# A change to a kernel

A Trainium2 kernel in raw Bass. Each change is traced through the code before it is run; then its result is given, and at the end why.

## The inputs

The reference program's inputs, by name, type and shape:

~~~text
x: float32 [4, 512, 128]
ctx_1024: float32 [4, 154, 128]
mask_1x1xSxS2_if1: int32 [1, 1, 512, 154]
L0_attn_Win: float32 [128, 256]
L0_attn_bin_: float32 [256]
L0_attn_Bp: float32 [256, 16]
L0_attn_Cp: float32 [16, 256]
L0_attn_Dp: float32 [256]
L0_attn_Wout: float32 [256, 128]
L0_attn_bout: float32 [128]
L0_xattn_Wq: float32 [128, 128]
L0_xattn_bq: float32 [128]
L0_xattn_Wk: float32 [128, 128]
L0_xattn_bk: float32 [128]
L0_xattn_Wv: float32 [128, 128]
L0_xattn_bv: float32 [128]
L0_xattn_Wo: float32 [128, 128]
L0_xattn_bo: float32 [128]
L0_ffn_router_w: float32 [8, 128]
L0_ffn_router_b: float32 [8]
L0_ffn_temperature: float32 [1]
L0_ffn_wg: float32 [8, 128, 256]
L0_ffn_wp: float32 [8, 128, 256]
L0_ffn_wo: float32 [8, 256, 128]
~~~

## The kernel

This version passes the check below. Parts that the changes do not touch are left out, as marked.

~~~python
from contextlib import ExitStack
import concourse.bass as bass
from concourse import mybir
P = 128
F32 = mybir.dt.float32
F32R = mybir.dt.float32r
BF16 = mybir.dt.bfloat16
I32 = mybir.dt.int32
ALU = mybir.AluOpType
ACT = mybir.ActivationFunctionType
AX = mybir.AxisListType
LN_EPS = 1e-5
DECAY = 0.9
ROUTE_EPS = 1e-8
TEMP_MIN = 0.1
SIGMOID_MAX = float(2 ** 60)
SINKHORN_ITERS = 3
MASKED = -float(2 ** 100)
def build_decoder(nc, x, ctx_seq, mask, Win, bin_, Bp, Cp, Dp, Wout, bout, Wq, bq, Wk, bk, Wv, bv,
                  Wo, bo, router_w, router_b, temperature, wg, wp, wo, out):
    NB, S, D = x.shape
    KEYS = ctx_seq.shape[1]
    INNER, STATE = Bp.shape
    E, _, FF = wg.shape
    H = 16
    DK = D // H
    T = S // P
    HI = INNER // P
    HF = FF // P
    K0 = P
    K1 = KEYS - K0
    Q = 32
    G = H // 4
    KPAD = K0 + Q
    PARTS = 3
    STACK = PARTS * PARTS * DK
    MROW = STACK
    DEEP = MROW + PARTS
    VC = Q
    QSCALE = float(DK) ** -0.5
    NBUF = 8
    LNS = ("mix", "att", "ffn")
    GB = 2
    GROUPS = NB // GB
    assert D == P and S == T * P and K1 <= Q and H * DK == D
    with ExitStack() as ctx:
        def sb(name, shape, dt=F32):
            return ctx.enter_context(nc.sbuf_tensor(name, shape, dt))
        def sem(name):
            return ctx.enter_context(nc.semaphore(name))
        def bank(name):
            return ctx.enter_context(nc.psum_tensor(name, [P, 512], F32))
        ident = sb("ident", [P, P])
        decay = sb("decay", [P, S])
        ident_bf = sb("ident_bf", [P, P], BF16)
        win = [sb("win_hi", [P, INNER], F32R), sb("win_lo", [P, INNER], F32R)]
        wscan = [sb("wscan_hi", [P, HI, D], F32R), sb("wscan_lo", [P, HI, D], F32R)]
        wskip = [sb("wskip_hi", [P, HI, D], F32R), sb("wskip_lo", [P, HI, D], F32R)]
        bp_sb = sb("bp_sb", [P, HI, STATE])
        cp_sb = sb("cp_sb", [STATE, INNER])
        bcprod = sb("bcprod", [P, HI, STATE])
        bc = sb("bc", [P, HI])
        dp_sb = sb("dp_sb", [P, HI])
# ... lines 64 to 71 left out
        rw_raw = sb("rw_raw", [E, D])
# ... lines 73 to 84 left out
        ctx_in = sb("ctx_in", [P, NB, 2, D])
        ln = {k: {"stats": sb(k + "_stats", [P, T, 6]), "mv": sb(k + "_mv", [P, T, 2]), "veps": sb(k + "_veps", [P, T]),
                  "rstd": sb(k + "_rstd", [P, T]), "nmean": sb(k + "_nmean", [P, T]),
                  "shift": sb(k + "_shift", [P, T])} for k in LNS}
        xn = sb("xn", [P, T, D])
# ... lines 90 to 98 left out
        k_stack = [sb("k_stack%d" % i, [DEEP, H, KPAD], BF16) for i in range(2)]
        sig = sb("sig", [P, HI, S])
        xi_f = sb("xi_f", [P, HI, S])
        xi = [sb("xi_hi", [P, HI, S], F32R), sb("xi_lo", [P, HI, S], F32R)]
# ... lines 103 to 129 left out
        q_stack = [sb("q_stack%d" % i, [DEEP, H, S], BF16) for i in range(2)]
        setup_f = ctxg[:, :, :].rearrange("p h n -> p (h n)")
        win_raw = setup_f[:, 0:INNER]
        wout_raw, wscan_f, wskip_f = (
            setup_f[:, INNER + i * HI * D:INNER + (i + 1) * HI * D].rearrange("p (h d) -> p h d", h=HI)
            for i in range(3))
# ... lines 136 to 140 left out
        pT, pA, pB, pS0, pS1, pS2, pC, pG = (bank(n) for n in ("pT", "pA", "pB", "pS0", "pS1", "pS2", "pC", "pG"))
        pAB = [pA, pB]
        pS = [pS0, pS1, pS2]
        KCOL, VCOL, RCOL = slice(0, KEYS), slice(2 * P, 3 * P), slice(3 * P, 4 * P)
# ... lines 145 to 149 left out
        k_scr = [nc.dram_tensor("k_scr%d" % b, [PARTS, DK, H, KPAD], BF16, kind="Internal").ap() for b in range(NB)]
        q_scr = [nc.dram_tensor("q_scr%d" % b, [PARTS, DK, H, S], BF16, kind="Internal").ap() for b in range(NB)]
# ... lines 152 to 157 left out
             "w_split", "expert_split", "mask_bias", "mask_transposed", "mask_copied", "neghalf_ready",
             "small_transposed", "rw_hi", "proj_transposed", "proj_hi", "proj_split", "win_hi", "win_split",
             "mix_weights", "key_rows_of_ones", "segments_ready"))
        s_x = [sem("x_in_ready%d" % b) for b in range(NB)]
        (s_ctx, s_ctxT, s_chi, s_clo, s_vps, s_ksplit, s_v, s_kscr, s_kst) = (
            sem(n) for n in ("ctx_in_ready", "ctx_transposed", "ctx_hi", "ctx_lo",
                             "kv_product", "k_split", "v_ready", "k_parts_in_dram", "k_stack_ready"))
        s_stat, s_mv, s_veps, s_rstd, s_xn, s_tT, s_hi, s_lo = (
            {k: sem(k + "_" + n) for k in LNS}
            for n in ("ln_stats", "ln_mean_var", "ln_var_eps", "ln_rstd", "ln_done", "act_transposed",
                      "act_hi_ready", "act_lo_ready"))
        s_nmean, s_shift = ({k: sem(k + "_" + n) for k in ("mix", "att")} for n in ("neg_mean", "ln_shift"))
        s_cnT, s_cnhi, s_cnlo = (sem(n) for n in ("attn_transposed", "attn_hi_ready", "attn_lo_ready"))
        (s_win, s_eneg, s_eplus, s_lnp, s_sig, s_xi, s_xihi, s_xilo, s_mix, s_scan, s_mixT, s_mixtr, s_x1, s_x1b) = (
            sem(n) for n in ("win_product", "exp_neg_ready", "one_plus_exp", "log_ready", "sigmoid_ready", "xi_ready", "xi_hi", "xi_lo",
                             "mix_product", "scan_done", "mix_ready", "mix_transposed", "x1_ready", "x1_bias"))
# ... lines 174 to 186 left out
        def at(b):
            return bass.ds(b, 1)
        def q_bank(b):
            return pA if b > 0 else pS2
        def score_bank(b, k):
            return pS[((NSA + NSB) * b + k) % len(pS)]
        def tokens_view(ps):
            return ps[:, 0:T * GB * E].rearrange("p (t b e) -> p t b e", t=T, b=GB)
        def f32(ap):
            return ap.bitcast(F32)
        def three_pass(eng, out_ap, lhs_hi, lhs_lo, rhs_hi, rhs_lo, start=True, stop=True):
            eng.matmul(out_ap, lhs_hi, rhs_hi, start=start, stop=False, skip_group_check=True)
            eng.matmul(out_ap, lhs_hi, rhs_lo, start=False, stop=False, skip_group_check=True)
            return eng.matmul(out_ap, lhs_lo, rhs_hi, start=False, stop=stop, skip_group_check=True)
        SA_UNITS = [(qt, hs) for qt in range(T) for hs in
                    ([0, 1, 2], [3, 4, 5], [6, 7, 8], [9, 10, 11], [12, 13], [14, 15])]
        NSA = len(SA_UNITS)
        SB_UNITS = [(g, j) for g in range(G) for j in (None, 0, 1, 2, 3)]
        NSB = len(SB_UNITS)
        AHEAD = 2
        WO_FIRST = (NSB * (NB - 1) + NSB - 5) % NBUF * S // (HF * D)
        N_SMALL = 5
        EXPERT_STEP = 2
        EXPERT_STEPS = 2 * E // EXPERT_STEP
        EXPERTS_AT = [17, 18, 19, 20, 21, 22, 23, 24]
        BUSY_FROM = 6
        LAST_AT = [3, 3, 6, 6]
        QUERIES_AT = [0, 4, 4, 4, 7, 7, 8, 9, 10, 11, 11, 11]
        KV_AT = [15, 15, 17, 25, 26, 26, 26, 27]
        MIX_AT = [0, 0, 5, 9, 9, 9, 13, 13, 13, 13, 14, 14, 15, 15, 16, 15, 15, 16, 16,
                  19, 22, 24, 26, 27, 27, 28, 28]
        POST_AT = [12, 12, 14, 25, 26, 26, 26, 29, 33, 33, 33, 30]
        GROUP_AT = [6, 6, 9, 9]
        LEFT_STEPS = [1, 1, 3, 2, 3, 3, 3] + SINKHORN_ITERS * [2, 2, 2, 2, 2] + [1, 1, 1, 1]
        ROUTER_AT = ([34, 35, 36, 37, 38, 39, 40, 41, 42, 44, 45],
                     [0, 0, 1, 1, 2, 5, 5, 5, 7, 10, 10, 10, 11, 11, 12, 15, 15, 15, 17, 20, 20, 30, 32, 34])
        TM_STEPS = 4
        EM_STEPS = 3
        ROUTE_STEPS = 12
        TM_PER = SINKHORN_ITERS * TM_STEPS + 1
        EM_PER = SINKHORN_ITERS * EM_STEPS
        def mix_in(b):
            return [("norm_stats", b, "mix"), ("norm_scale", b, "mix"), ("norm", b, "mix"), ("norm_T", b, "mix"),
                    ("hi", b, "mix"), ("lo", b, "mix"), ("win", b, 0), ("exp_neg", b, 0), ("exp_neg", b, 1),
                    ("one_plus", b, 0), ("one_plus", b, 1), ("sigmoid", b, 0), ("sigmoid", b, 1), ("xi", b, 0),
                    ("xi", b, 1), ("xi_hi", b, 0), ("xi_lo", b, 0), ("xi_hi", b, 1), ("xi_lo", b, 1)]
        def mix_out(b):
            return [("mix_product", b, 0), ("mix_product", b, 1), ("scan", b, 0), ("mix_T", b, 0), ("x1", b, 0),
                    ("norm_stats", b, "att"), ("norm_scale", b, "att"), ("x1_bias", b, 0)]
        def queries(b):
            return [("norm", b, "att"), ("norm_T", b, "att"), ("hi", b, "att"), ("lo", b, "att"),
                    ("q_product", b, 0)] + [("q_split", b, n) for n in range(5)] + [
                ("q_park", b, 0), ("q_fetch", b, 0)]
        def keys_values(b):
            return [("ctx_T", b, 0), ("ctx_hi", b, 0), ("ctx_lo", b, 0), ("kv_product", b, 0), ("k_split", b, 0),
                    ("k_park", b, 0), ("k_fetch", b, 0), ("values", b, 0)]
        def last_group(b):
            return [("weigh", b, G - 1), ("copy_group", b, G - 1), ("by_token", b, G - 1), ("attn_norm", b, G - 1)]
        def router(grp):
            steps = [("logits", grp, 0)]
            for it in range(SINKHORN_ITERS):
                steps += [(name, grp, it) for name in
                          ("expert_max", "expert_exp", "expert_sum", "expert_ln", "expert_log", "to_experts",
                           "token_max", "token_exp", "token_log", "to_tokens")]
            return steps + [("gate_exp", grp, 0), ("gates", grp, 0), ("gates", grp, 1), ("gates", grp, 2)]
        def post(b):
            return [("attn_T", b, 0), ("attn_hi", b, 0), ("attn_lo", b, 0), ("out_product", b, 0), ("x2", b, 0),
                    ("norm_stats", b, "ffn"), ("norm_scale", b, "ffn"), ("norm", b, "ffn"), ("norm_T", b, "ffn"),
                    ("hi", b, "ffn"), ("lo", b, "ffn"), ("residual", b, 0)]
        first = mix_in(0)
        WIN = first.index(("win", 0, 0))
        second = mix_in(1)
        WIN1 = WIN + 1
        STEPS = (first[:1] + [("setup_win", 0, 0)] + first[1:2] + [("ones", 0, 0)] + first[2:WIN + 1]
                 + [("setup_proj", 0, 0), ("ctx_T", 0, 0)] + first[WIN + 1:] + [("setup_mix", 0, 0)]
                 + keys_values(0)[1:] + mix_out(0)[:2] + second[:2] + mix_out(0)[2:3] + [("setup_mask", 0, 0)]
                 + mix_out(0)[3:5] + second[2:4] + mix_out(0)[5:] + second[4:WIN1] + queries(0)[:4]
                 + second[WIN1:WIN1 + 2] + queries(0)[4:] + [("load_experts", 0, 0)] + second[WIN1 + 2:] + mix_out(1))
        for b in range(NB):
            slots = [[] for _ in range(NSA + NSB + 3)]
            for u in range(NSA):
# ... lines 268 to 273 left out
            for u in range(NSB):
                slots[B0 + u].append(("scores", b, u))
            def place(steps, at_slots):
                for step, slot in zip(steps, at_slots, strict=True):
                    slots[slot].append(step)
            if b > 0:
                place(last_group(b - 1), LAST_AT)
            if b == 0:
                place([("split_experts", 0, n) for n in range(EXPERT_STEPS)], EXPERTS_AT)
            if b + 1 < NB:
                place(queries(b + 1), QUERIES_AT)
            if b > 0:
                place(post(b - 1), POST_AT)
            if b + 1 < NB:
                place(keys_values(b + 1), KV_AT)
            if b + 2 < NB:
                place(mix_in(b + 2) + mix_out(b + 2), MIX_AT)
            if b == NB - 2:
                place(router(0)[:len(ROUTER_AT[0])], ROUTER_AT[0])
            elif b == NB - 1:
# ... lines 294 to 311 left out
        def _(sp):
            sp.dma_start(res[:, 0, :, :], x[0].rearrange("(t p) d -> p t d", p=P)).then_inc(s_x[0], 16)
            sp.dma_start(win_raw, Win).then_inc(s_wwin, 16)
            sp.dma_start(bin_sb[:, :], bin_.rearrange("(h p) -> p h", p=P),
                         allow_slow_non_contiguous=True).then_inc(s_wwin, 16)
            sp.dma_start(ctx_in[:, :, 0, :], ctx_seq[:, 0:K0, :].rearrange("b k d -> k b d")).then_inc(s_ctx, 16)
            sp.dma_start(ctx_in[0:K1, :, 1, :], ctx_seq[:, K0:KEYS, :].rearrange("b k d -> k b d")).then_inc(s_ctx, 16)
            for n, w in enumerate((Wq, Wk, Wv, Wo)):
                sp.dma_start(proj_raw[:, n, :], w).then_inc(s_wproj, 16)
            sp.dma_start(bk_sb[:, :], bk.rearrange("(p o) -> p o", o=1)).then_inc(s_wproj, 16)
            sp.dma_start(bv_row[:, :], bv.partition_broadcast(P)).then_inc(s_wproj, 16)
            sp.dma_start(wout_raw, Wout.rearrange("(h p) d -> p h d", p=P)).then_inc(s_wmix, 16)
            sp.dma_start(cp_sb[:, :], Cp).then_inc(s_wmix, 16)
            sp.dma_start(bp_sb[:, :, :], Bp.rearrange("(h p) n -> p h n", p=P)).then_inc(s_wmix, 16)
            sp.dma_start(dp_sb[:, :], Dp.rearrange("(h p) -> p h", p=P),
                         allow_slow_non_contiguous=True).then_inc(s_wmix, 16)
            sp.dma_start(rw_raw[:, :], router_w).then_inc(s_wmix, 16)
            sp.dma_start(bout_sb[:, :], bout.rearrange("(p o) -> p o", o=1)).then_inc(s_wsmall, 16)
            sp.dma_start(bq_sb[:, :], bq.rearrange("(p o) -> p o", o=1)).then_inc(s_wsmall, 16)
            sp.dma_start(bo_row[:, :], bo.partition_broadcast(P)).then_inc(s_wsmall, 16)
# ... lines 332 to 335 left out
            for step, b, n in STEPS:
                if step == "load_experts":
                    for i in range(2, NB):
                        sp.dma_start(res[:, i, :, :], x[i].rearrange("(t p) d -> p t d", p=P)).then_inc(s_x[i], 16)
                    sp.wait_ge(s_qst, 16 * PARTS)
                    sp.dma_start(wgp_raw[:, 0, :, :], wg.rearrange("e d f -> d e f")).then_inc(s_wgp, 16)
                    sp.dma_start(wgp_raw[:, 1, :, :], wp.rearrange("e d f -> d e f")).then_inc(s_wgp, 16)
                elif step == "k_park":
                    sp.wait_ge(s_ksplit, 5 * b + 5)
                    sp.wait_ge(s_kones, 10)
                    for a in range(PARTS):
                        sp.dma_start(k_scr[b][a].rearrange("d h n -> h d n"), k_parts[:, a, :]).then_inc(s_kscr, 16)
                elif step == "k_fetch":
                    if b > 0:
                        sp.wait_ge(s_kst, 16 * PARTS * PARTS * b)
                    sp.wait_ge(s_kscr, 16 * PARTS * (b + 1))
                    if b >= 2:
                        sp.wait_ge(s_sb, NSB * (b - 1))
                    for a in range(PARTS):
                        for p_ in range(PARTS):
                            r0 = (a * PARTS + p_) * DK
                            sp.dma_start(k_stack[b % 2][r0:r0 + DK, :, :], k_scr[b][a]).then_inc(s_kst, 16)
                elif step == "q_park":
                    sp.wait_ge(s_qsplit, 5 * b + 5)
                    for p_ in range(PARTS):
                        sp.dma_start(q_scr[b][p_].rearrange("d h n -> h d n"), q_parts[:, p_, :]).then_inc(s_qscr, 16)
                elif step == "q_fetch":
                    if b > 0:
                        sp.wait_ge(s_qst, 16 * PARTS * b)
                    sp.wait_ge(s_qscr, 16 * PARTS * (b + 1))
                    if b >= 2:
                        sp.wait_ge(s_sb, NSB * (b - 1))
                    for a in range(PARTS):
                        rows = slice(a * PARTS * DK, (a + 1) * PARTS * DK)
                        sp.dma_start(q_stack[b % 2][rows, :, :], q_scr[b].rearrange("p d h n -> (p d) h n")
                                     ).then_inc(s_qst, 16)
            sp.wait_ge(s_pv, G * NB - 1)
            sp.dma_start(wo_sb[:, 0:WO_FIRST, :, :], wo[0:WO_FIRST].rearrange("e (h p) d -> p e h d", p=P)
                         ).then_inc(s_wo, 16)
# ... lines 375 to 382 left out
        def _(pool):
# ... lines 384 to 394 left out
            for step, b, n in STEPS:
# ... lines 396 to 412 left out
                elif step == "norm_scale":
                    pool.wait_ge(s_mv[n], T * (b + 1))
                    pool.tensor_scalar(ln[n]["veps"][:, :], ln[n]["mv"][:, :, 1], LN_EPS, None, ALU.add
                                       ).then_inc(s_veps[n], 1)
                    pool.wait_ge(s_veps[n], b + 1)
                    pool.tensor_tensor(ln[n]["rstd"][:, :], ln[n]["veps"][:, :], neghalf[:, :], ALU.pow
                                       ).then_inc(s_rstd[n], 1)
                    if n != "ffn":
                        pool.tensor_scalar(ln[n]["nmean"][:, :], ln[n]["mv"][:, :, 0], -1.0, None, ALU.mult
                                           ).then_inc(s_nmean[n], 1)
                        pool.wait_ge(s_rstd[n], b + 1)
                        pool.wait_ge(s_nmean[n], b + 1)
                        pool.tensor_tensor(ln[n]["shift"][:, :], ln[n]["nmean"][:, :], ln[n]["rstd"][:, :], ALU.mult
                                           ).then_inc(s_shift[n], 1)
                elif step == "xi_lo":
                    pool.wait_ge(s_xihi, HI * b + n + 1)
                    pool.tensor_tensor(xi[1][:, n, :], xi_f[:, n, :], f32(xi[0][:, n, :]), ALU.subtract
                                       ).then_inc(s_xilo, 1)
# ... lines 431 to 438 left out
        def _(act):
# ... lines 440 to 444 left out
            def relu_of(b, i):
                N = E * HF
                act.wait_ge(s_gp, N * b + i + 1)
                act.wait_ge(s_hid, AHEAD + N * b + i - 1)
                act.activation(relu[:, i % 2, :], pGate[i % 2][:, :], ACT.Relu).then_inc(s_relu, 1)
            for step, b, n in STEPS:
# ... lines 451 to 457 left out
                elif step == "setup_mix":
                    act.wait_ge(s_cpT, 1)
                    act.copy(rwT[0][:, :], pC[:, HI * STATE:HI * STATE + E]).then_inc(s_rwhi, 1)
                elif step == "setup_mask":
                    for n, dst in enumerate((mbiasT, mbiasT_rem)):
                        act.wait_ge(s_maskT, n + 1)
                        act.copy(dst[:, :], (pG_bf, pC_bf)[n][:, 0:S]).then_inc(s_maskTc, 1)
                elif step == "split_experts":
                    act.wait_ge(s_wgp, 32)
# ... lines 467 to 472 left out
                    act.copy(cT[0][:, :], pT[:, 0:KEYS])
                    act.copy(cR[0][:, :, 0:K1], pT[:, K0:KEYS].unsqueeze(1).broadcast_to([P, 4, K1])
                             ).then_inc(s_chi, 1)
                elif step == "norm" and n != "ffn":
                    act.wait_ge(s_shift[n], b + 1)
                    if n == "att":
                        act.wait_ge(s_tT["mix"], b + 1 if b > 0 else 2)
                    elif b == 1:
                        act.wait_ge(s_tT["mix"], 1)
                    elif b > 1:
                        act.wait_ge(s_tT["att"], b)
                    src = x1[:, :, :] if n == "att" else res[:, b, :, :]
                    for t in range(T):
                        act.activation(xn[:, t, :], src[:, t, :], ACT.Identity, scale=ln[n]["rstd"][:, t:t + 1],
                                       bias=ln[n]["shift"][:, t:t + 1]).then_inc(s_xn[n], 1)
                elif step == "hi":
                    act.wait_ge(s_tT[n], b + 1)
# ... lines 490 to 552 left out
            N = E * HF
# ... lines 554 to 557 left out
        def _(dve):
# ... lines 559 to 563 left out
            def split3(src, parts, done, at, steps=range(4)):
                for n in steps:
                    dve.wait_ge(done, at + n)
                    if n in (0, 2):
                        last = dve.tensor_copy(parts(n // 2), src)
                    elif n == 1:
                        last = dve.tensor_tensor(src, src, parts(0), ALU.subtract)
                    else:
                        last = dve.tensor_tensor(parts(2), src, parts(1), ALU.subtract)
                    last.then_inc(done, 1)
            def normed(b, kind):
                return {"mix": res[:, b, :, :], "att": x1[:, :, :], "ffn": x2[:, :, :]}[kind]
            dve.sem_inc(s_hid, AHEAD)
            dve.sem_inc(s_acc, AHEAD)
            def hidden(b, i):
                done = E * HF * b + i
                dve.wait_ge(s_relu, AHEAD + done + 1)
                dve.wait_ge(s_up, done + 1)
                dve.wait_ge(s_down, AHEAD + done - 1)
                dve.tensor_tensor(hid[:, i % 2, :], relu[:, i % 2, :], pUp[i % 2][:, :], ALU.mult).then_inc(s_hid, 1)
            def gated_sum(b, e):
                if isinstance(b, int) and e == 0:
                    dve.wait_ge(s_res, b + 1)
                dve.wait_ge(s_down, AHEAD + E * HF * b + HF * (e + 1))
                if e > 0:
                    dve.wait_ge(s_acc, AHEAD + T * (E * b + e))
                for t in range(T):
                    row = res[:, at(b), t, :].rearrange("p o d -> p (o d)")
                    dve.scalar_tensor_tensor(out=row, in0=pO[:, t * D:(t + 1) * D], scalar=w_gate[:, t, at(b), e],
                                             in1=row, op0=ALU.mult, op1=ALU.add).then_inc(s_acc, 1)
            def wide(col):
                return col.unsqueeze(3).broadcast_to([P, T, GB, E])
            def gates(grp, part):
                def of(name):
                    return route[name][:, grp, :, :, :]
                def flat(name):
                    return of(name).rearrange("p t b e -> p (t b e)")
                def col(name):
                    return rcol[name][:, grp, :, :]
                def step(n, ins):
                    ins.then_inc(s_route, 1)
                    dve.wait_ge(s_route, ROUTE_STEPS * grp + n)
# ... lines 606 to 610 left out
                    step(4, dve.tensor_tensor(of("norm"), of("gate"), wide(col("left")), ALU.mult))
# ... lines 612 to 632 left out
            for step, b, n in STEPS:
# ... lines 634 to 640 left out
                elif step == "setup_mix":
                    dve.wait_ge(s_rwhi, 1)
                    dve.wait_ge(s_wmix, 16 * 5)
                    dve.tensor_tensor(rwT[1][:, :], pC[:, HI * STATE:HI * STATE + E], f32(rwT[0][:, :]),
                                      ALU.subtract)
                    dve.tensor_tensor(bcprod[:, :, :], bp_sb[:, :, :],
                                      pC[:, 0:HI * STATE].rearrange("p (h n) -> p h n", h=HI), ALU.mult
                                      ).then_inc(s_bc, 1)
                    dve.wait_ge(s_bc, 1)
                    dve.tensor_reduce(bc[:, :], bcprod[:, :, :], AX.X, ALU.add).then_inc(s_bc, 1)
                    for h in range(HI):
                        dve.tensor_scalar(wskip_f[:, h, :], wout_raw[:, h, :], dp_sb[:, h:h + 1], None, ALU.mult)
                    dve.wait_ge(s_bc, 2)
                    for h in range(HI):
                        last = dve.tensor_scalar(wscan_f[:, h, :], wout_raw[:, h, :], bc[:, h:h + 1], None, ALU.mult)
                    last.then_inc(s_bc, 1)
                    dve.wait_ge(s_bc, 3)
                    dve.tensor_copy(wskip[0][:, :, :], wskip_f)
                    dve.tensor_copy(wscan[0][:, :, :], wscan_f).then_inc(s_bc, 1)
                    dve.wait_ge(s_bc, 4)
# ... lines 661 to 700 left out
                elif step == "norm_stats":
# ... lines 702 to 705 left out
                    for t in range(T):
                        dve.bn_stats(ln[n]["stats"][:, t, :], normed(b, n)[:, t, :]).then_inc(s_stat[n], 1)
                    for t in range(T):
                        dve.wait_ge(s_stat[n], T * b + t + 1)
                        dve.bn_aggr(ln[n]["mv"][:, t, :], ln[n]["stats"][:, t, :]).then_inc(s_mv[n], 1)
                elif step == "norm" and n == "ffn":
                    dve.wait_ge(s_rstd[n], b + 1)
                    for t in range(T):
                        dve.tensor_scalar(xn_post[:, t, :], x2[:, t, :], ln[n]["mv"][:, t, 0:1],
                                          ln[n]["rstd"][:, t:t + 1], ALU.subtract, ALU.mult).then_inc(s_xn[n], 1)
                elif step == "lo":
                    dve.wait_ge(s_hi[n], b + 1)
# ... lines 718 to 810 left out
                    dve.tensor_scalar(route["norm"][:, b, :, :, :], logit[:, b, :, :, :], rtemp[:, 0:1], None,
                                      ALU.mult).then_inc(s_tm, 1)
# ... lines 813 to 855 left out
        def _(pe):
            pe.wait_ge(s_ident, 1)
            def transposes(dst, src):
                for t in range(T):
                    last = pe.transpose(dst[:, t * P:(t + 1) * P], src(t), ident[:, :])
                return last
            def bank_free(b, k):
                before = (NSA + NSB) * b + k - len(pS)
                if before >= 0:
                    row, k = divmod(before, NSA + NSB)
                    if k < NSA:
                        pe.wait_ge(s_red, NSA * row + k + 1)
                    else:
                        pe.wait_ge(s_exp, NSB * row + k - NSA + 1)
            pe.sem_inc(s_down, AHEAD)
            def up(b, i):
                N = E * HF
                e, hf = divmod(i, HF)
                cols = slice(hf * P, (hf + 1) * P)
                x3_b = [half[:, at(b), :].rearrange("p o n -> p (o n)") for half in x3]
                pe.wait_ge(s_relu, AHEAD + N * b + i - 1)
                three_pass(pe, pGate[i % 2][:, :], wgp[0][:, 0, e, cols], wgp[1][:, 0, e, cols], x3_b[0], x3_b[1]
                           ).then_inc(s_gp, 1)
                pe.wait_ge(s_hid, AHEAD + N * b + i - 1)
                three_pass(pe, pUp[i % 2][:, :], wgp[0][:, 1, e, cols], wgp[1][:, 1, e, cols], x3_b[0], x3_b[1]
                           ).then_inc(s_up, 1)
            def down(b, i):
                N = E * HF
                e, hf = divmod(i, HF)
                pe.wait_ge(s_hid, AHEAD + N * b + i + 1)
                if hf == 0:
                    pe.wait_ge(s_acc, AHEAD + T * (E * b + e))
                for t in range(T):
                    toks = slice(t * P, (t + 1) * P)
                    last = pe.matmul(pO[:, toks], hid[:, i % 2, toks], wo_sb[:, e, hf, :],
                                     start=(hf == 0 and t == 0), stop=(hf == HF - 1), skip_group_check=True)
                last.then_inc(s_down, 1)
            for step, b, n in STEPS:
# ... lines 894 to 898 left out
                elif step == "setup_mix":
                    pe.wait_ge(s_wmix, 16 * 5)
                    for h in range(HI):
                        pe.transpose(pC[:, h * STATE:(h + 1) * STATE], cp_sb[:, h * P:(h + 1) * P],
                                     ident[0:STATE, 0:STATE])
                    pe.transpose(pC[:, HI * STATE:HI * STATE + E], rw_raw[:, :], ident[0:E, 0:E]).then_inc(s_cpT, 1)
                elif step == "setup_mask":
                    pe.wait_ge(s_identb, 1)
                    pe.wait_ge(s_maskb, 1)
                    pe.wait_ge(s_v, 1)
# ... lines 909 to 926 left out
                elif step == "kv_product":
# ... lines 928 to 939 left out
                    three_pass(pe, pG[:, RCOL], flat[0], flat[1], proj[0][:, 2, :], proj[1][:, 2, :],
                               start=False).then_inc(s_vps, 1)
                elif step == "norm_T":
                    pe.wait_ge(s_xn[n], T * (b + 1))
                    if n == "ffn":
                        pe.wait_ge(s_cnlo, b + 1)
                        if b + 2 < NB:
                            pe.wait_ge(s_v, b + 3)
                        transposes(pG, lambda t: xn_post[:, t, :]).then_inc(s_tT[n], 1)
                    else:
                        if n == "mix" and b == 1:
                            pe.wait_ge(s_x1, 1)
                        elif n == "mix" and b > 1:
                            pe.wait_ge(s_lo["att"], b)
                        elif n == "att":
                            pe.wait_ge(s_x1, b + 1)
                            pe.wait_ge(s_lo["mix"], b + 1 if b > 0 else 2)
                        transposes(pT, lambda t: xn[:, t, :]).then_inc(s_tT[n], 1)
                elif step == "win":
                    pe.wait_ge(s_hi["mix"], b + 1)
                    pe.wait_ge(s_lo["mix"], b + 1)
                    pe.wait_ge(s_winsplit, 1)
                    if b > 0:
# ... lines 963 to 969 left out
                elif step == "mix_product":
                    pe.wait_ge(s_mixw, 1)
                    w, dst = ((wscan, pA), (wskip, pB))[n]
                    for h in range(HI):
                        pe.wait_ge(s_xihi, HI * b + HI)
                        pe.wait_ge(s_xilo, HI * b + h + 1)
                        last = three_pass(pe, dst[:, :], w[0][:, h, :], w[1][:, h, :], xi[0][:, h, :],
                                          xi[1][:, h, :], start=(h == 0), stop=(h == HI - 1))
                    last.then_inc(s_mix, 1)
                elif step == "mix_T":
                    pe.wait_ge(s_mixT, b + 1)
# ... lines 981 to 989 left out
                elif step == "scores_max":
                    qt, hs = SA_UNITS[n]
                    if n == 0:
                        pe.wait_ge(s_maskTc, 2)
                        pe.wait_ge(s_kst, 16 * PARTS * PARTS * (b + 1))
                        pe.wait_ge(s_qst, 16 * PARTS * (b + 1))
                    bank_free(b, n)
                    dst = score_bank(b, n)
                    if n >= BUSY_FROM:
# ... lines 999 to 1110 left out
            N = E * HF
# ... lines 1112 to 1117 left out
_INS = ["x", "ctx_1024", "mask_1x1xSxS2_if1", "L0_attn_Win", "L0_attn_bin_", "L0_attn_Bp", "L0_attn_Cp", "L0_attn_Dp",
# ... lines 1119 to 1121 left out
_OUTS = [((4, 512, 128), "float32")]
def kernel(**inputs):
# ... lines 1124 to 1129 left out
    for name in _INS:
        a = _np.ascontiguousarray(inputs[name])
        arrays[f"in_{name}_dram"] = a
        args.append(nc.dram_tensor(f"in_{name}_dram", a.shape, _mybir.dt.from_np(a.dtype), kind="ExternalInput").ap())
    for i, (shape, dtype) in enumerate(_OUTS):
        dt = _mybir.dt.from_np(_np.dtype(dtype))
        args.append(nc.dram_tensor(f"out_{i}_dram", shape, dt, kind="ExternalOutput").ap())
# ... lines 1137 to 1141 left out
~~~

## The check

Each version is built for the chip and then run in the instruction-level simulator with its race detector on. The run must end, and the outputs must be finite and agree with the reference within bounds. A version can fail by a data race, a semaphore race, a deadlock, NaN or inf, wrong values, a read of memory that it has not written, or a refusal by the build. The simulator fills memory that was never written with NaN and refuses most reads of bytes that still belong to an earlier tile.

## Change 1, to the kernel above

~~~diff
--- before.py
+++ after.py
@@ -158,6 +158,7 @@
              "w_split", "expert_split", "mask_bias", "mask_transposed", "mask_copied", "neghalf_ready",
              "small_transposed", "rw_hi", "proj_transposed", "proj_hi", "proj_split", "win_hi", "win_split",
              "mix_weights", "key_rows_of_ones", "segments_ready"))
+        s_qfirst = [sem("first_q_stack_ready%d" % i) for i in range(3)]
         s_x = [sem("x_in_ready%d" % b) for b in range(NB)]
         (s_ctx, s_ctxT, s_chi, s_clo, s_vps, s_ksplit, s_v, s_kscr, s_kst) = (
             sem(n) for n in ("ctx_in_ready", "ctx_transposed", "ctx_hi", "ctx_lo",
@@ -198,8 +199,9 @@
             eng.matmul(out_ap, lhs_hi, rhs_hi, start=start, stop=False, skip_group_check=True)
             eng.matmul(out_ap, lhs_hi, rhs_lo, start=False, stop=False, skip_group_check=True)
             return eng.matmul(out_ap, lhs_lo, rhs_hi, start=False, stop=stop, skip_group_check=True)
-        SA_UNITS = [(qt, hs) for qt in range(T) for hs in
-                    ([0, 1, 2], [3, 4, 5], [6, 7, 8], [9, 10, 11], [12, 13], [14, 15])]
+        HEADS = [[0, 1, 2], [3, 4, 5], [6, 7, 8], [9, 10, 11], [12, 13], [14, 15]]
+        SA_UNITS = [(qt, hs) for hs in HEADS for qt in range(T)]
+        CHUNKS = [(0, 6), (6, 12), (12, 16)]
         NSA = len(SA_UNITS)
         SB_UNITS = [(g, j) for g in range(G) for j in (None, 0, 1, 2, 3)]
         NSB = len(SB_UNITS)
@@ -210,6 +212,11 @@
         EXPERT_STEPS = 2 * E // EXPERT_STEP
         EXPERTS_AT = [17, 18, 19, 20, 21, 22, 23, 24]
         BUSY_FROM = 6
+        SECOND_AT = [0, 1, 2, 4, 5, 5, 5, 6]
+        FIRST_QUERIES_AT = [6, 9, 9, 10, 11, 12, 13, 14, 15, 16, 16, 16]
+        FIRST_KV_AT = [18, 18, 20, 25, 26, 26, 26, 27]
+        FIRST_MIX_AT = [7, 7, 11, 13, 13, 14, 16, 16, 16, 17, 17, 18, 18, 19, 20, 20, 20, 21, 21,
+                        25, 26, 28, 31, 32, 32, 33, 33]
         LAST_AT = [3, 3, 6, 6]
         QUERIES_AT = [0, 4, 4, 4, 7, 7, 8, 9, 10, 11, 11, 11]
         KV_AT = [15, 15, 17, 25, 26, 26, 26, 27]
@@ -253,15 +260,12 @@
             return [("attn_T", b, 0), ("attn_hi", b, 0), ("attn_lo", b, 0), ("out_product", b, 0), ("x2", b, 0),
                     ("norm_stats", b, "ffn"), ("norm_scale", b, "ffn"), ("norm", b, "ffn"), ("norm_T", b, "ffn"),
                     ("hi", b, "ffn"), ("lo", b, "ffn"), ("residual", b, 0)]
-        first = mix_in(0)
-        WIN = first.index(("win", 0, 0))
-        second = mix_in(1)
-        WIN1 = WIN + 1
-        STEPS = (first[:1] + [("setup_win", 0, 0)] + first[1:2] + [("ones", 0, 0)] + first[2:WIN + 1]
-                 + [("setup_proj", 0, 0), ("ctx_T", 0, 0)] + first[WIN + 1:] + [("setup_mix", 0, 0)]
-                 + keys_values(0)[1:] + mix_out(0)[:2] + second[:2] + mix_out(0)[2:3] + [("setup_mask", 0, 0)]
-                 + mix_out(0)[3:5] + second[2:4] + mix_out(0)[5:] + second[4:WIN1] + queries(0)[:4]
-                 + second[WIN1:WIN1 + 2] + queries(0)[4:] + [("load_experts", 0, 0)] + second[WIN1 + 2:] + mix_out(1))
+        m0, o0, q0, kv0, m1 = mix_in(0), mix_out(0), queries(0), keys_values(0), mix_in(1)
+        WIN, XI = m0.index(("win", 0, 0)), m0.index(("xi", 0, 0))
+        STEPS = (m0[:1] + [("setup_win", 0, 0)] + m0[1:2] + [("ones", 0, 0)] + m0[2:3]
+                 + [("setup_mix", 0, 0), ("mix_weights", 0, 0)] + m0[3:WIN] + [("mix_weights", 0, 1)] + m0[WIN:]
+                 + [("setup_proj", 0, 0)] + kv0[:3] + o0[:2] + [("setup_mask", 0, 0)] + m1[:1] + o0[2:6] + kv0[3:5]
+                 + o0[6:] + q0[:4] + kv0[5:] + q0[4:] + [("mask_T", 0, 0)] + m1[1:] + [("load_experts", 0, 0)])
         for b in range(NB):
             slots = [[] for _ in range(NSA + NSB + 3)]
             for u in range(NSA):
@@ -276,18 +280,20 @@
             def place(steps, at_slots):
                 for step, slot in zip(steps, at_slots, strict=True):
                     slots[slot].append(step)
+            if b == 0:
+                place(mix_out(1), SECOND_AT)
             if b > 0:
                 place(last_group(b - 1), LAST_AT)
             if b == 0:
                 place([("split_experts", 0, n) for n in range(EXPERT_STEPS)], EXPERTS_AT)
             if b + 1 < NB:
-                place(queries(b + 1), QUERIES_AT)
+                place(queries(b + 1), FIRST_QUERIES_AT if b == 0 else QUERIES_AT)
             if b > 0:
                 place(post(b - 1), POST_AT)
             if b + 1 < NB:
-                place(keys_values(b + 1), KV_AT)
+                place(keys_values(b + 1), FIRST_KV_AT if b == 0 else KV_AT)
             if b + 2 < NB:
-                place(mix_in(b + 2) + mix_out(b + 2), MIX_AT)
+                place(mix_in(b + 2) + mix_out(b + 2), FIRST_MIX_AT if b == 0 else MIX_AT)
             if b == NB - 2:
                 place(router(0)[:len(ROUTER_AT[0])], ROUTER_AT[0])
             elif b == NB - 1:
@@ -314,18 +320,18 @@
             sp.dma_start(win_raw, Win).then_inc(s_wwin, 16)
             sp.dma_start(bin_sb[:, :], bin_.rearrange("(h p) -> p h", p=P),
                          allow_slow_non_contiguous=True).then_inc(s_wwin, 16)
-            sp.dma_start(ctx_in[:, :, 0, :], ctx_seq[:, 0:K0, :].rearrange("b k d -> k b d")).then_inc(s_ctx, 16)
-            sp.dma_start(ctx_in[0:K1, :, 1, :], ctx_seq[:, K0:KEYS, :].rearrange("b k d -> k b d")).then_inc(s_ctx, 16)
+            sp.dma_start(cp_sb[:, :], Cp).then_inc(s_wmix, 16)
+            sp.dma_start(bp_sb[:, :, :], Bp.rearrange("(h p) n -> p h n", p=P)).then_inc(s_wmix, 16)
+            sp.dma_start(dp_sb[:, :], Dp.rearrange("(h p) -> p h", p=P),
+                         allow_slow_non_contiguous=True).then_inc(s_wmix, 16)
+            sp.dma_start(wout_raw, Wout.rearrange("(h p) d -> p h d", p=P)).then_inc(s_wmix, 16)
+            sp.dma_start(rw_raw[:, :], router_w).then_inc(s_wmix, 16)
             for n, w in enumerate((Wq, Wk, Wv, Wo)):
                 sp.dma_start(proj_raw[:, n, :], w).then_inc(s_wproj, 16)
             sp.dma_start(bk_sb[:, :], bk.rearrange("(p o) -> p o", o=1)).then_inc(s_wproj, 16)
             sp.dma_start(bv_row[:, :], bv.partition_broadcast(P)).then_inc(s_wproj, 16)
-            sp.dma_start(wout_raw, Wout.rearrange("(h p) d -> p h d", p=P)).then_inc(s_wmix, 16)
-            sp.dma_start(cp_sb[:, :], Cp).then_inc(s_wmix, 16)
-            sp.dma_start(bp_sb[:, :, :], Bp.rearrange("(h p) n -> p h n", p=P)).then_inc(s_wmix, 16)
-            sp.dma_start(dp_sb[:, :], Dp.rearrange("(h p) -> p h", p=P),
-                         allow_slow_non_contiguous=True).then_inc(s_wmix, 16)
-            sp.dma_start(rw_raw[:, :], router_w).then_inc(s_wmix, 16)
+            sp.dma_start(ctx_in[:, :, 0, :], ctx_seq[:, 0:K0, :].rearrange("b k d -> k b d")).then_inc(s_ctx, 16)
+            sp.dma_start(ctx_in[0:K1, :, 1, :], ctx_seq[:, K0:KEYS, :].rearrange("b k d -> k b d")).then_inc(s_ctx, 16)
             sp.dma_start(bout_sb[:, :], bout.rearrange("(p o) -> p o", o=1)).then_inc(s_wsmall, 16)
             sp.dma_start(bq_sb[:, :], bq.rearrange("(p o) -> p o", o=1)).then_inc(s_wsmall, 16)
             sp.dma_start(bo_row[:, :], bo.partition_broadcast(P)).then_inc(s_wsmall, 16)
@@ -337,7 +343,8 @@
                 if step == "load_experts":
                     for i in range(2, NB):
                         sp.dma_start(res[:, i, :, :], x[i].rearrange("(t p) d -> p t d", p=P)).then_inc(s_x[i], 16)
-                    sp.wait_ge(s_qst, 16 * PARTS)
+                    for chunk in s_qfirst:
+                        sp.wait_ge(chunk, 16 * PARTS)
                     sp.dma_start(wgp_raw[:, 0, :, :], wg.rearrange("e d f -> d e f")).then_inc(s_wgp, 16)
                     sp.dma_start(wgp_raw[:, 1, :, :], wp.rearrange("e d f -> d e f")).then_inc(s_wgp, 16)
                 elif step == "k_park":
@@ -347,28 +354,32 @@
                         sp.dma_start(k_scr[b][a].rearrange("d h n -> h d n"), k_parts[:, a, :]).then_inc(s_kscr, 16)
                 elif step == "k_fetch":
                     if b > 0:
-                        sp.wait_ge(s_kst, 16 * PARTS * PARTS * b)
+                        sp.wait_ge(s_kst, 16 * PARTS * b)
                     sp.wait_ge(s_kscr, 16 * PARTS * (b + 1))
                     if b >= 2:
                         sp.wait_ge(s_sb, NSB * (b - 1))
                     for a in range(PARTS):
-                        for p_ in range(PARTS):
-                            r0 = (a * PARTS + p_) * DK
-                            sp.dma_start(k_stack[b % 2][r0:r0 + DK, :, :], k_scr[b][a]).then_inc(s_kst, 16)
+                        rows = k_stack[b % 2][a * PARTS * DK:(a + 1) * PARTS * DK, :, :]
+                        sp.dma_start(rows.rearrange("(p d) h n -> p d (h n)", p=PARTS),
+                                     k_scr[b][a].rearrange("d h n -> d (h n)").unsqueeze(0).broadcast_to(
+                                         [PARTS, DK, H * KPAD])).then_inc(s_kst, 16)
                 elif step == "q_park":
                     sp.wait_ge(s_qsplit, 5 * b + 5)
                     for p_ in range(PARTS):
                         sp.dma_start(q_scr[b][p_].rearrange("d h n -> h d n"), q_parts[:, p_, :]).then_inc(s_qscr, 16)
                 elif step == "q_fetch":
-                    if b > 0:
-                        sp.wait_ge(s_qst, 16 * PARTS * b)
+                    if b > 1:
+                        sp.wait_ge(s_qst, 16 * PARTS * (b - 1))
                     sp.wait_ge(s_qscr, 16 * PARTS * (b + 1))
                     if b >= 2:
                         sp.wait_ge(s_sb, NSB * (b - 1))
-                    for a in range(PARTS):
-                        rows = slice(a * PARTS * DK, (a + 1) * PARTS * DK)
-                        sp.dma_start(q_stack[b % 2][rows, :, :], q_scr[b].rearrange("p d h n -> (p d) h n")
-                                     ).then_inc(s_qst, 16)
+                    pieces = [(0, H)] if b > 0 else CHUNKS
+                    for i, (h0, h1) in enumerate(pieces):
+                        for a in range(PARTS):
+                            rows = slice(a * PARTS * DK, (a + 1) * PARTS * DK)
+                            sp.dma_start(q_stack[b % 2][rows, h0:h1, :],
+                                         q_scr[b][:, :, h0:h1, :].rearrange("p d h n -> (p d) h n")
+                                         ).then_inc(s_qst if b > 0 else s_qfirst[i], 16)
             sp.wait_ge(s_pv, G * NB - 1)
             sp.dma_start(wo_sb[:, 0:WO_FIRST, :, :], wo[0:WO_FIRST].rearrange("e (h p) d -> p e h d", p=P)
                          ).then_inc(s_wo, 16)
@@ -417,11 +428,11 @@
                     pool.wait_ge(s_veps[n], b + 1)
                     pool.tensor_tensor(ln[n]["rstd"][:, :], ln[n]["veps"][:, :], neghalf[:, :], ALU.pow
                                        ).then_inc(s_rstd[n], 1)
-                    if n != "ffn":
+                    if n != "ffn" and b > 0:
                         pool.tensor_scalar(ln[n]["nmean"][:, :], ln[n]["mv"][:, :, 0], -1.0, None, ALU.mult
                                            ).then_inc(s_nmean[n], 1)
                         pool.wait_ge(s_rstd[n], b + 1)
-                        pool.wait_ge(s_nmean[n], b + 1)
+                        pool.wait_ge(s_nmean[n], b)
                         pool.tensor_tensor(ln[n]["shift"][:, :], ln[n]["nmean"][:, :], ln[n]["rstd"][:, :], ALU.mult
                                            ).then_inc(s_shift[n], 1)
                 elif step == "xi_lo":
@@ -458,7 +469,7 @@
                 elif step == "setup_mix":
                     act.wait_ge(s_cpT, 1)
                     act.copy(rwT[0][:, :], pC[:, HI * STATE:HI * STATE + E]).then_inc(s_rwhi, 1)
-                elif step == "setup_mask":
+                elif step == "mask_T":
                     for n, dst in enumerate((mbiasT, mbiasT_rem)):
                         act.wait_ge(s_maskT, n + 1)
                         act.copy(dst[:, :], (pG_bf, pC_bf)[n][:, 0:S]).then_inc(s_maskTc, 1)
@@ -473,13 +484,11 @@
                     act.copy(cT[0][:, :], pT[:, 0:KEYS])
                     act.copy(cR[0][:, :, 0:K1], pT[:, K0:KEYS].unsqueeze(1).broadcast_to([P, 4, K1])
                              ).then_inc(s_chi, 1)
-                elif step == "norm" and n != "ffn":
-                    act.wait_ge(s_shift[n], b + 1)
+                elif step == "norm" and n != "ffn" and b > 0:
+                    act.wait_ge(s_shift[n], b)
                     if n == "att":
-                        act.wait_ge(s_tT["mix"], b + 1 if b > 0 else 2)
-                    elif b == 1:
-                        act.wait_ge(s_tT["mix"], 1)
-                    elif b > 1:
+                        act.wait_ge(s_tT["mix"], b + 1)
+                    else:
                         act.wait_ge(s_tT["att"], b)
                     src = x1[:, :, :] if n == "att" else res[:, b, :, :]
                     for t in range(T):
@@ -646,6 +655,7 @@
                     dve.tensor_tensor(bcprod[:, :, :], bp_sb[:, :, :],
                                       pC[:, 0:HI * STATE].rearrange("p (h n) -> p h n", h=HI), ALU.mult
                                       ).then_inc(s_bc, 1)
+                elif step == "mix_weights" and n == 0:
                     dve.wait_ge(s_bc, 1)
                     dve.tensor_reduce(bc[:, :], bcprod[:, :, :], AX.X, ALU.add).then_inc(s_bc, 1)
                     for h in range(HI):
@@ -654,6 +664,7 @@
                     for h in range(HI):
                         last = dve.tensor_scalar(wscan_f[:, h, :], wout_raw[:, h, :], bc[:, h:h + 1], None, ALU.mult)
                     last.then_inc(s_bc, 1)
+                elif step == "mix_weights":
                     dve.wait_ge(s_bc, 3)
                     dve.tensor_copy(wskip[0][:, :, :], wskip_f)
                     dve.tensor_copy(wscan[0][:, :, :], wscan_f).then_inc(s_bc, 1)
@@ -708,6 +719,13 @@
                     for t in range(T):
                         dve.wait_ge(s_stat[n], T * b + t + 1)
                         dve.bn_aggr(ln[n]["mv"][:, t, :], ln[n]["stats"][:, t, :]).then_inc(s_mv[n], 1)
+                elif step == "norm" and n != "ffn" and b == 0:
+                    dve.wait_ge(s_rstd[n], 1)
+                    if n == "att":
+                        dve.wait_ge(s_tT["mix"], 1)
+                    for t in range(T):
+                        dve.tensor_scalar(xn[:, t, :], normed(b, n)[:, t, :], ln[n]["mv"][:, t, 0:1],
+                                          ln[n]["rstd"][:, t:t + 1], ALU.subtract, ALU.mult).then_inc(s_xn[n], 1)
                 elif step == "norm" and n == "ffn":
                     dve.wait_ge(s_rstd[n], b + 1)
                     for t in range(T):
@@ -902,7 +920,7 @@
                         pe.transpose(pC[:, h * STATE:(h + 1) * STATE], cp_sb[:, h * P:(h + 1) * P],
                                      ident[0:STATE, 0:STATE])
                     pe.transpose(pC[:, HI * STATE:HI * STATE + E], rw_raw[:, :], ident[0:E, 0:E]).then_inc(s_cpT, 1)
-                elif step == "setup_mask":
+                elif step == "mask_T":
                     pe.wait_ge(s_identb, 1)
                     pe.wait_ge(s_maskb, 1)
                     pe.wait_ge(s_v, 1)
@@ -940,21 +958,22 @@
                     three_pass(pe, pG[:, RCOL], flat[0], flat[1], proj[0][:, 2, :], proj[1][:, 2, :],
                                start=False).then_inc(s_vps, 1)
                 elif step == "norm_T":
-                    pe.wait_ge(s_xn[n], T * (b + 1))
                     if n == "ffn":
+                        pe.wait_ge(s_xn[n], T * (b + 1))
                         pe.wait_ge(s_cnlo, b + 1)
                         if b + 2 < NB:
                             pe.wait_ge(s_v, b + 3)
                         transposes(pG, lambda t: xn_post[:, t, :]).then_inc(s_tT[n], 1)
                     else:
-                        if n == "mix" and b == 1:
-                            pe.wait_ge(s_x1, 1)
-                        elif n == "mix" and b > 1:
+                        if n == "mix" and b > 0:
                             pe.wait_ge(s_lo["att"], b)
                         elif n == "att":
                             pe.wait_ge(s_x1, b + 1)
-                            pe.wait_ge(s_lo["mix"], b + 1 if b > 0 else 2)
-                        transposes(pT, lambda t: xn[:, t, :]).then_inc(s_tT[n], 1)
+                            pe.wait_ge(s_lo["mix"], b + 1)
+                        for t in range(T):
+                            pe.wait_ge(s_xn[n], T * b + t + 1)
+                            last = pe.transpose(pT[:, t * P:(t + 1) * P], xn[:, t, :], ident[:, :])
+                        last.then_inc(s_tT[n], 1)
                 elif step == "win":
                     pe.wait_ge(s_hi["mix"], b + 1)
                     pe.wait_ge(s_lo["mix"], b + 1)
@@ -971,10 +990,14 @@
                     pe.wait_ge(s_mixw, 1)
                     w, dst = ((wscan, pA), (wskip, pB))[n]
                     for h in range(HI):
-                        pe.wait_ge(s_xihi, HI * b + HI)
+                        pe.wait_ge(s_xihi, HI * b + h + 1)
+                        for i in range(2):
+                            pe.matmul(dst[:, :], w[i][:, h, :], xi[0][:, h, :], start=(h == 0 and i == 0), stop=False,
+                                      skip_group_check=True)
+                    for h in range(HI):
                         pe.wait_ge(s_xilo, HI * b + h + 1)
-                        last = three_pass(pe, dst[:, :], w[0][:, h, :], w[1][:, h, :], xi[0][:, h, :],
-                                          xi[1][:, h, :], start=(h == 0), stop=(h == HI - 1))
+                        last = pe.matmul(dst[:, :], w[0][:, h, :], xi[1][:, h, :], start=False, stop=(h == HI - 1),
+                                         skip_group_check=True)
                     last.then_inc(s_mix, 1)
                 elif step == "mix_T":
                     pe.wait_ge(s_mixT, b + 1)
@@ -991,8 +1014,11 @@
                     qt, hs = SA_UNITS[n]
                     if n == 0:
                         pe.wait_ge(s_maskTc, 2)
-                        pe.wait_ge(s_kst, 16 * PARTS * PARTS * (b + 1))
-                        pe.wait_ge(s_qst, 16 * PARTS * (b + 1))
+                        pe.wait_ge(s_kst, 16 * PARTS * (b + 1))
+                        if b > 0:
+                            pe.wait_ge(s_qst, 16 * PARTS * b)
+                    if b == 0 and qt == 0 and hs[0] in [h0 for h0, _ in CHUNKS]:
+                        pe.wait_ge(s_qfirst[[h0 for h0, _ in CHUNKS].index(hs[0])], 16 * PARTS)
                     bank_free(b, n)
                     dst = score_bank(b, n)
                     if n >= BUSY_FROM:
~~~

### Trace

1. Hunks in order.
 - Three semaphores `s_qfirst` are added.
 - `SA_UNITS` becomes head-major, and `CHUNKS` is new.
 - Slot lists for row 0 are added (`SECOND_AT`, `FIRST_*`).
 - The prologue `STEPS` is rebuilt, with steps `mix_weights` and `mask_T`. `mix_out(1)` moves into row 0's slots.
 - The SP load order changes (`s_wmix`, `s_ctx`).
 - `load_experts` waits on `s_qfirst`.
 - `k_fetch` issues 3 DMAs instead of 9. `q_fetch` of row 0 is cut in head chunks.
 - Pool skips `nmean` and `shift` for row 0. ACT skips row 0's norm, and DVE does it into `xn`.
 - `setup_mix` is split on DVE.
 - `norm_T` waits per token tile on `s_xn` and writes `pT`.
 - `mix_product` is reordered on `pA`/`pB`.
 - `scores_max` gets new waits.

2. Loads. `s_wmix` still gets Cp, Bp, Dp, Wout and router_w, five in all, and both waits are `16 * 5`. `s_ctx` still gets two and `s_wproj` six. Every wait seen here is for a full total, so the new order cannot satisfy one early.

3. Early `setup_mix`. PE waits `s_wmix` 80 and transposes into `pC`; ACT copies `rwT[0]` and raises `s_rwhi`; DVE follows with `bcprod`, giving `s_bc` 1. `mix_weights` 0 waits 1, reduces to give 2, then builds `wscan_f` to give 3. `mix_weights` 1 waits 3. That is the old chain cut at its own waits. Does any engine wait on a later step? The loads carry no wait on printed steps, and DVE's `norm(0)` before it needs only Pool's `s_rstd`. The chain runs. Whether the left-out `setup_proj` lines use `pC` cannot be seen.

4. Row 0 norm on DVE. `dve.wait_ge(s_rstd[n], 1)` follows Pool's pow, which follows `s_veps` and `s_mv`. So `mv` and `rstd` are complete, including DVE's own `bn_aggr` output through `s_mv`. For "att", `xn` still holds the mix tile until PE has transposed it: `dve.wait_ge(s_tT["mix"], 1)` covers this. The old wait of 2 existed because mix(1) ran earlier; now `m1[1:]` stands after `q0`, so waiting for 2 would hang and 1 is right. Operands are fp32 SBUF tensors with `[P,1]` pointer scalars, the same form as the ffn norm.

5. Counts left behind by row 0. `s_nmean` and `s_shift` are 0 after row 0. Row 1 increments to 1 and waits `b` = 1; row 3 waits 3 after the third increment. ACT waits `s_shift` at `b`, the same. Could the left-out start of `norm_stats` wait on `s_nmean`? Those lines are not printed, so this is not decided. The needed order exists without it: DVE's `lo` follows `s_hi`, then `s_tT`, then `s_xn`.

6. Mixed incrementers of `s_xn`. DVE makes the first 4, ACT the rest. ACT's norm(1,"mix") waits `s_tT["att"]` 1, and PE raises that only after consuming `s_xn["mix"]` 4 and `s_xn["att"]` 4. ACT's norm(1,"att") waits `s_tT["mix"]` 2, which PE raises after norm_T(0,"att"). The two sources never overlap.

7. `pT` order. norm_T(0,"att") waits `s_x1` 1 and `s_lo["mix"]` 1. norm_T(1,"mix") waits `s_lo["att"]` 1, which lies beyond `s_x1` 1, so the dropped `s_x1` wait is implied. In row 0's slots, x1(1) is in 5, att norm(1) in 6, norm_T(1) in 9, lo in 10, norm_T(2,"mix") in 13 with wait `s_lo["att"]` 2, win(2) in 16, ctx_T(1) in 18. PE's `win` waits `s_lo["mix"]` 3 before ctx_T(1), so the mix tile in `pT` has been read. mix_T(2) in 31 follows ctx_lo in 20; its own left-out waits cannot be checked.

8. `mix_product`. Old code waited for both `s_xihi` before writing `pA`. Now n=0, h=0 writes `pA` after count `HI*b+1`. Is `pA` still being read as win's output? If `pAB` holds win half h, half 0 was consumed before xi_hi(b,0); the consumers' lines are left out. `pB` is written only in n=1, after n=0 has awaited all counts. The start flag is set only at h=0, i=0; the last lo product has stop. Hi·hi, lo·hi and hi·lo each occur once per h, so the sum is unchanged apart from order.

9. `q_fetch` chunks. Row 0: 3 pieces × 3 copies, each piece on its own semaphore to 48. PE waits at `qt == 0` for heads 0, 6 and 12; heads 3 and 9 lie in already awaited chunks. `load_experts` waits all three. Row 1 needs no earlier `s_qst`; row 2 waits 48 × 1 and PE waits 48 × b. No wait is short.

10. Head-major units. NSA stays T × 6 = 24 if T = 4, and `bank_free` counts units, not query tiles. Left-out readers of `SA_UNITS` cannot be checked; the printed one unpacks `qt, hs` by index. mask_T waits `s_v` 1 and follows `values` in `STEPS`, and scores wait `s_maskTc` 2.

11. `k_fetch` addressing. Destination `"(p d) h n -> p d (h n)"` gives [3, 8, 2560] with both leading dims stepping partitions: 8 rows and 1 row. Source is [0-step 3, 8, 2560], matching in shape, 24 rows per a, so rows 0..71 are all named once. Counts: 3 × 16 = 48 per row, and the waits `16 * PARTS * b` and `(b + 1)` agree. Is the form legal? The Trainium skill's DMA rules warn that a non-leading dim stepping whole partitions builds and runs but mis-addresses on the chip, the partition coming from dim 0 only. On that reading only partitions 0, 8, 16 of each group are reached, other rows stay unwritten, and data spills into later tensors. The same rule says the pattern builds; whether the simulator follows the pattern as named or the chip's reading is not stated. This stays open as the largest risk.

12. Weighing. Semaphore totals, reuse of `xn` and the chunk waits close by printed lines. The riskiest access is the `k_fetch` destination. As named it covers exactly the 72 rows that PE awaits with `pe.wait_ge(s_kst, 16 * PARTS * (b + 1))`. If the simulator applied the dim-0 rule, `k_stack` rows would stay unwritten. The forecast is a pass with reserve.

Verdict before the run: it passes the check (chance of passing: 60 in 100).

### Result

The version was refused by the build.

~~~text
AssertionError: Cannot rearrange SBTensorHandle or PSumTensorHandle across different partitions
  line 1163, in kernel: build_decoder(nc, *args)
  line 317, in build_decoder: @block.sync
  line 363, in _: sp.dma_start(rows.rearrange("(p d) h n -> p d (h n)", p=PARTS),
~~~

## Trying a fix

The assertion says that a rearrange of an on-chip tensor may not cross partitions. Line 363 is `rows.rearrange("(p d) h n -> p d (h n)", p=PARTS)`: `rows` is 24 partitions of `k_stack`, and the new view splits them into 3 by 8. Step 11 marked this destination as the largest risk but expected the build to accept it. The change set it off by merging three copies per `a`. The repeated DRAM source `k_scr[b][a]` has no single row step. A repair has to name one contiguous block of `DK` partitions per copy, so 9 copies, and `s_kst` must then count 144 per row in both printed waits. `q_fetch` slices whole partitions and regroups only DRAM, so it lacks the slip.

~~~diff
--- before.py
+++ after.py
@@ -355,13 +355,12 @@
                 elif step == "k_fetch":
                     if b > 0:
-                        sp.wait_ge(s_kst, 16 * PARTS * b)
+                        sp.wait_ge(s_kst, 16 * PARTS * PARTS * b)
                     sp.wait_ge(s_kscr, 16 * PARTS * (b + 1))
                     if b >= 2:
                         sp.wait_ge(s_sb, NSB * (b - 1))
                     for a in range(PARTS):
-                        rows = k_stack[b % 2][a * PARTS * DK:(a + 1) * PARTS * DK, :, :]
-                        sp.dma_start(rows.rearrange("(p d) h n -> p d (h n)", p=PARTS),
-                                     k_scr[b][a].rearrange("d h n -> d (h n)").unsqueeze(0).broadcast_to(
-                                         [PARTS, DK, H * KPAD])).then_inc(s_kst, 16)
+                        for p_ in range(PARTS):
+                            r0 = (a * PARTS + p_) * DK
+                            sp.dma_start(k_stack[b % 2][r0:r0 + DK, :, :], k_scr[b][a]).then_inc(s_kst, 16)
                 elif step == "q_park":
                     sp.wait_ge(s_qsplit, 5 * b + 5)
@@ -1015,5 +1014,5 @@
                     if n == 0:
                         pe.wait_ge(s_maskTc, 2)
-                        pe.wait_ge(s_kst, 16 * PARTS * (b + 1))
+                        pe.wait_ge(s_kst, 16 * PARTS * PARTS * (b + 1))
                         if b > 0:
                             pe.wait_ge(s_qst, 16 * PARTS * b)
~~~

Each copy now takes 8 whole partitions with no regrouping on chip, and the nine copies fill rows 0 to 71 once. Increments of 144 per row match the waits at `144 * b` and `144 * (b + 1)`, so no stack is read early. The refusal came before the simulator ran, so a second fault may be hidden: the early `setup_mix` on `pC`, the new slots and the left-out `SA_UNITS` readers remain unproved. A pass is somewhat more likely than not. Chance of passing: 68 in 100.

The patched version passed the check.

The run confirms that the destination view was the fault that stopped the build and that no second one fails the check; the patched version was not run on a chip. The patch cures the fault and gives up the merge from nine copies to three. The try's "A repair has to name one contiguous block of `DK` partitions per copy" is too strong: a DRAM scratch holding each part three times could feed a plain 24-row slice.

## Why change 1 failed

The deciding rule comes from the message: a rearrange of an SBUF or PSUM handle may not go across partitions, and the new view splits the partition dim. The Trainium skill's DMA rules name the same kind of pattern but say that it "Builds and runs but mis-addresses". On building, message and skill disagree, and this builder refuses. Before the change, the slice `r0:r0 + DK` took whole partitions without a rearrange, which protected these lines.

On a chip. The build refuses this version, so no program exists and nothing reaches a chip.

The trace in hindsight. Step 11 went wrong. It found the right line and wrote "both leading dims stepping partitions", then took from the skill's rule that "The same rule says the pattern builds". That sentence describes patterns that got through a build; it was not tested against this builder's own `rearrange`. Step 12 then rested the pass on the 72 rows being named and on the matching counts, which cannot matter if the view is never made.

The printed code gave a contrast to check. The SBUF rearranges shown, such as `ctxg[:, :, :].rearrange("p h n -> p (h n)")` and `setup_f[...]` with `"p (h d) -> p h d"`, leave `p` whole. Those that split or merge a leading dim, such as `q_scr[b].rearrange("p d h n -> (p d) h n")` before the change, work on DRAM tensors. Of the printed rearranges, the new line alone splits an SBUF leading dim. This contrast raises the suspicion; the message settles it.

The arithmetic in step 11 (2560 columns, 72 rows, 48 per row) recounts correctly.

To carry over. Wherever an SBUF or PSUM handle is rearranged in raw Bass, as when several DMAs are merged into one, check that the `rearrange` leaves the partition dim whole; this builder refuses a rearrange of an `SBTensorHandle` or `PSumTensorHandle` across partitions, though regrouping the leading dims is accepted on a DRAM tensor.
